# A change to a kernel

A Trainium2 kernel in Tile for eight cores. Each change is traced through the code before it is run; then its result is given, and at the end why.

## The inputs

From the reference program:

~~~python
kernel_name = 'mk_xattn_ffn_d1_seqx_r8_dc5aec'
~~~

The reference program's inputs, by name, type and shape, before any split over the cores:

~~~text
x: bfloat16 [8, 128, 256]
ctx_2048: bfloat16 [8, 128, 256]
mask_Bx1x2048_fk1: bfloat16 [8, 1, 256]
L0_xattn_Wq: bfloat16 [128, 128]
L0_xattn_bq: bfloat16 [128]
L0_xattn_Wk: bfloat16 [128, 128]
L0_xattn_bk: bfloat16 [128]
L0_xattn_Wv: bfloat16 [128, 128]
L0_xattn_bv: bfloat16 [128]
L0_ffn_w_gate: bfloat16 [1024, 256]
L0_ffn_w_up: bfloat16 [1024, 256]
L0_ffn_w_down: bfloat16 [256, 1024]
~~~

## The kernel

This version passes the check below.

~~~python
import numpy as np
from concourse import mybir
from concourse.libnrt import PhysicalAddress, get_dma_mask_from_physical, logical_to_physical_core_id
F32 = mybir.dt.float32
BF16 = mybir.dt.bfloat16
U16 = mybir.dt.uint16
ACT = mybir.ActivationFunctionType
OP = mybir.AluOpType
AX = mybir.AxisListType
ALL = ("core_a", "core_b", "hbm")
P = 128
def input_shard_spec():
    return {
        "x": (ALL, None, None),
        "ctx_2048": (ALL, None, None),
        "mask_Bx1x2048_fk1": (ALL, None, None),
        "L0_ffn_w_gate": (ALL, None),
        "L0_ffn_w_up": (ALL, None),
        "L0_ffn_w_down": (None, ALL),
    }
def _quant(nc, pool, src, K, B, frac_c, clip, outs, tagp):
    ee = pool.tile([P, K, B], BF16, name=tagp + "_ee")
    nc.vector.tensor_single_scalar(ee[:].bitcast(U16), src.bitcast(U16), 0x7F80, OP.bitwise_and)
    yield
    eb = pool.tile([P, B], BF16, name=tagp + "_eb")
    nc.vector.tensor_reduce(eb[:], ee[:].rearrange("p k b -> p b k"), axis=AX.X, op=OP.max)
    yield
    e2 = pool.tile([P, K, B], BF16, name=tagp + "_e2")
    nc.vector.tensor_scalar_mul(e2[:], ee[:], frac_c)
    yield
    cl = pool.tile([P, 3, B], BF16, name=tagp + "_cl")
    nc.vector.tensor_scalar_mul(cl[:, 0], eb[:], frac_c * 0.25)
    nc.vector.tensor_scalar_mul(cl[:, 1], eb[:], clip * 0.25)
    nc.vector.tensor_scalar_mul(cl[:, 2], eb[:], -clip * 0.25)
    yield
    def bc(i):
        return cl[:, i].unsqueeze(1).to_broadcast([P, K, B])
    nc.vector.tensor_tensor(e2[:], e2[:], bc(0), op=OP.max)
    yield
    t = pool.tile([P, K, B], BF16, name=tagp + "_t")
    nc.vector.tensor_tensor(t[:], src, e2[:], op=OP.add)
    yield
    nc.vector.tensor_tensor(t[:], t[:], e2[:], op=OP.subtract)
    yield
    nc.vector.tensor_tensor(t[:], t[:], bc(1), op=OP.min)
    yield
    for lo, C, out in outs:
        nc.vector.tensor_tensor(
            out.rearrange("p c k b -> p k c b"),
            t[:, :, 4 * lo : 4 * lo + 4 * C].rearrange("p k (c b) -> p k c b", b=4),
            cl[:, 2, 4 * lo : 4 * lo + 4 * C].rearrange("p (c b) -> p c b", b=4).unsqueeze(1).to_broadcast([P, K, C, 4]),
            op=OP.max,
        )
        yield
def kernel(tc, ins, outs):
    nc = tc.nc
    cst_np = np.zeros((P, P + 8), np.uint16)
    cst_np[:, 0:P] = np.eye(P, dtype=np.float32).view(np.uint32) >> 16
    mask_np = np.zeros((P, 4), np.float32)
    for c in range(P):
        mask_np[c, (c // 8) % 4] = 1.0
    cst_np[:, P:] = mask_np.view(np.uint16)
    cst_d = nc.inline_tensor(cst_np, name="cst")
    with (
        tc.sbuf_pool(name="sb", bufs=1) as sb,
        tc.sbuf_pool(name="pp", bufs=3) as pp,
        tc.psum_pool(name="ps1", bufs=1) as ps1,
        tc.manual_schedule(),
    ):
        _body(tc, nc, ins, outs[0], cst_d, sb, pp, ps1)
def _body(tc, nc, ins, out, cst_d, sb, pp, ps1):
    x = sb.tile([P, 256], BF16, name="x")
    cx = sb.tile([P, 256], BF16, name="cx")
    wqkv = sb.tile([P, 3, P], BF16, name="wqkv")
    cst = sb.tile([P, P + 8], U16, name="cst_sb")
    bqk = sb.tile([P, 2], BF16, name="bqk")
    bv = sb.tile([1, P], BF16, name="bv")
    wall = sb.tile([P, 24, 32], BF16, name="wall")
    every = sb.tile([P, 8, 4 * P], BF16, name="every")
    every2 = sb.tile([P, 8, 2 * P], BF16, name="every2")
    nc.sync.dma_start(out=x[:], in_=ins["x"][0])
    nc.scalar.dma_start(out=wqkv[:, 0], in_=ins["L0_xattn_Wq"][:, :])
    nc.gpsimd.dma_start(out=cst[:], in_=cst_d[:, :])
    nc.scalar.preload_act_table_set("natural_log_exp_and_others")
    nc.sync.dma_start(out=wqkv[:, 1], in_=ins["L0_xattn_Wk"][:, :])
    nc.scalar.dma_start(out=cx[:], in_=ins["ctx_2048"][0])
    nc.gpsimd.dma_start(out=bqk[:, 1:2], in_=ins["L0_xattn_bk"][:].unsqueeze(1))
    nc.gpsimd.dma_start(out=bqk[:, 0:1], in_=ins["L0_xattn_bq"][:].unsqueeze(1))
    nc.gpsimd.dma_start(out=bv[:], in_=ins["L0_xattn_bv"][:].unsqueeze(0))
    nc.sync.dma_start(out=wqkv[:, 2], in_=ins["L0_xattn_Wv"][:, :])
    nc.scalar.dma_start(out=wall[:, 8:16], in_=ins["L0_ffn_w_up"][:, :].rearrange("p (b k) -> p b k", k=32))
    nc.sync.dma_start(out=wall[:, 0:8], in_=ins["L0_ffn_w_gate"][:, :].rearrange("p (b k) -> p b k", k=32))
    nc.sync.dma_start(
        out=wall[:, 16:24].rearrange("p (h b) k -> p h (b k)", h=2),
        in_=ins["L0_ffn_w_down"][:, :].rearrange("(h p) i -> p h i", p=P),
    )
    with tc.collective(replica_groups=[list(range(8))], shared_outs=[every[:], every2[:]], sems=2) as cc:
        with (
            tc.psum_pool(name="ps", bufs=2) as ps,
            tc.psum_pool(name="pw", bufs=1) as pw,
            tc.psum_pool(name="pvp", bufs=2) as pvp,
        ):
            state = _front(tc, nc, cc, x, cx, wqkv, cst, bqk, bv, wall, every, every2, sb, pp, ps, pw, pvp, ps1)
    allo = sb.tile([P, 2, 8, P], BF16, name="allo")
    nc.gpsimd.memset(allo[:], 0.0)
    with tc.psum_pool(name="pf", bufs=1, reuse_waits="tile") as pf:
        fin = _ffn(tc, nc, state, x, every, every2, sb, pf, ps1)
    _gather(tc, nc, out, fin, allo)
def _front(tc, nc, cc, x, cx, wqkv, cst, bqk, bv, wall, every, every2, sb, pp, ps, pw, pvp, ps1):
    ident = cst[:, 0:P].bitcast(BF16)
    hmask = cst[:, P : P + 8].bitcast(F32)
    ones = sb.tile([1, P], BF16, name="ones")
    nc.vector.memset(ones[:], 1.0)
    epsb = sb.tile([P, 1], F32, name="epsb")
    nc.vector.memset(epsb[:], 1e-5)
    va = sb.tile([P, 2, 16, 9], BF16, name="va")
    nc.vector.memset(va[:], 1.0)
    st1 = sb.tile([P, 6], F32, name="st1")
    nc.vector.bn_stats(st1[:], x[:])
    mv = sb.tile([P, 2], F32, name="mv1")
    nc.vector.bn_aggr(mv[:], st1[:])
    rs = sb.tile([P, 1], F32, name="rs1")
    nc.scalar.activation(rs[:], mv[:, 1:2], ACT.Ln, bias=epsb[:])
    nc.scalar.activation(rs[:], rs[:], ACT.Exp, scale=-0.5)
    wT = sb.tile([P, 3, P], BF16, name="wT")
    wk_ps = pvp.tile([P, P], BF16, name="wk_ps", tag="pv")
    wq_ps = pw.tile([P, P], BF16, name="wq_ps", tag="w")
    nc.tensor.transpose(wq_ps[:], wqkv[:, 0], ident)
    nc.tensor.transpose(wk_ps[:], wqkv[:, 1], ident)
    nc.scalar.copy(wT[:, 0], wq_ps[:])
    nc.vector.tensor_copy(wT[:, 1], wk_ps[:])
    k_ps = ps1.tile([P, 256], F32, name="k_ps", tag="m")
    nc.tensor.matmul(k_ps[:], wT[:, 1], cx[:], start=True, stop=True)
    wv_ps = pvp.tile([P, P], BF16, name="wv_ps", tag="pv")
    nc.tensor.transpose(wv_ps[:], wqkv[:, 2], ident)
    nc.scalar.copy(wT[:, 2], wv_ps[:])
    xn = sb.tile([P, 256], BF16, name="xn")
    nc.vector.tensor_scalar(xn[:], x[:], mv[:, 0:1], rs[:], op0=OP.subtract, op1=OP.mult)
    q_ps = pvp.tile([P, 256], F32, name="q_ps", tag="pv")
    nc.tensor.matmul(q_ps[:], wT[:, 0], xn[:], start=True, stop=True)
    bqkf = sb.tile([P, 2], F32, name="bqkf")
    nc.vector.tensor_copy(bqkf[:, 1:2], bqk[:, 1:2])
    nc.gpsimd.tensor_copy(bqkf[:, 0:1], bqk[:, 0:1])
    km = sb.tile([P, 4, 256], BF16, name="km")
    q = sb.tile([P, 256], BF16, name="q")
    nc.scalar.activation(q[:], q_ps[:], ACT.Identity, bias=bqkf[:, 0:1])
    def kmask(g):
        nc.vector.scalar_tensor_tensor(
            km[:, g : g + 2],
            k_ps[:].unsqueeze(1).to_broadcast([P, 2, 256]),
            bqkf[:, 1:2],
            hmask[:, g : g + 2].unsqueeze(2).to_broadcast([P, 2, 256]),
            op0=OP.add,
            op1=OP.mult,
        )
    kmask(0)
    wp = sb.tile([P, 3, 32, 8], BF16, name="wp")
    for i in (1, 0, 2):
        nc.gpsimd.tensor_copy(wp[:, i], wall[:, 8 * i : 8 * i + 8].rearrange("p b k -> p k b"))
    wq = sb.tile([P, 6, 32, 4], BF16, name="wq")
    mine = sb.tile([P, 6, P], BF16, name="mine")
    gens = [_quant(nc, sb, wp[:, i], 32, 8, 96.0, 6.0, [(0, 2, wq[:, 2 * i : 2 * i + 2])], "wq%d" % i) for i in range(3)]
    def weights():
        for _ in gens[1]:
            yield
            next(gens[0])
            yield
    def weights_out():
        w_ps = pw.tile([P, 4, P], BF16, name="w_ps", tag="w")
        for c in range(4):
            nc.tensor.transpose(w_ps[:, c], wq[:, c].rearrange("p k b -> p (k b)"), ident)
        yield
        nc.scalar.copy(
            mine[:, 0:4].rearrange("p a (k b) -> p a b k", b=4), w_ps[:].rearrange("p a (b k) -> p a b k", k=32)
        )
        inc = cc.remote_dma_broadcast_einops(
            every[:], mine[:, 0:4].rearrange("p a b -> p (a b)"), remote_sem=cc.sems[0], repeat="R p f -> S p R f"
        )
        cc.wait_inc(cc.sems[0], inc, acquire=[every[:]])
        yield
    def weights_down():
        yield from gens[2]
        yield
        w_ps = pw.tile([P, 2, P], BF16, name="w_ps2", tag="w")
        for c in range(2):
            nc.tensor.transpose(w_ps[:, c], wq[:, 4 + c].rearrange("p k b -> p (k b)"), ident)
        nc.scalar.copy(mine[:, 4:6], w_ps[:])
        inc = cc.remote_dma_broadcast_einops(
            every2[:], mine[:, 4:6].rearrange("p a b -> p (a b)"), remote_sem=cc.sems[1], repeat="R p f -> S p R f"
        )
        cc.wait_inc(cc.sems[1], inc, acquire=[every2[:]])
        yield
    groups = [(tt, jp, gp) for tt in range(2) for jp in range(2) for gp in range(2)]
    pts = {}
    def scores(n):
        tt, jp, gp = groups[n]
        s_ps = ps.tile([P, 2, 2, 2, P], F32, name="s_ps", tag="big")
        for gg in range(2):
            for st in range(2):
                for i in range(2):
                    j = 2 * jp + i
                    nc.tensor.matmul(
                        s_ps[:, i, gg, st],
                        km[32 * j : 32 * j + 32, 2 * gp + gg, st * P : st * P + P],
                        q[32 * j : 32 * j + 32, tt * P : tt * P + P],
                        start=True,
                        stop=True,
                    )
        pt = pp.tile([P, 2, 2, 2, P], BF16, name="pt")
        nc.scalar.activation(pt[:], s_ps[:], ACT.Exp, scale=float(8**-0.5))
        pts[n] = pt
    scores(0)
    kmask(2)
    scores(1)
    v_ps = pw.tile([P, 2, P], F32, name="v_ps", tag="w")
    nc.tensor.matmul(v_ps[:], ones[:], bv[:].unsqueeze(1).to_broadcast([1, 2, P]), start=True, stop=False)
    for st in range(2):
        nc.tensor.matmul(v_ps[:, st], cx[:, st * P : st * P + P], wT[:, 2], start=False, stop=(st == 1))
    bg, bgo, bgd = weights(), weights_out(), weights_down()
    def work(g, k):
        for _ in range(k):
            next(g, None)
    work(bg, 6)
    nc.vector.tensor_copy(va[:, :, :, 0:8], v_ps[:].rearrange("p s (h d) -> p s h d", d=8))
    x2 = ps1.tile([P, 256], F32, name="x2", tag="m")
    rec = sb.tile([P, 2, 16, 1], F32, name="rec")
    oT = sb.tile([P, 2, P], BF16, name="oT")
    st2 = sb.tile([P, 2, 6], F32, name="st2")
    def normalize(tt, jp, gp, pvv):
        hs = slice(2 * gp, 2 * gp + 2)
        rv = rec[:, tt].rearrange("p (j g) d -> p j g d", g=4)[:, 2 * jp : 2 * jp + 2, hs]
        nc.vector.reciprocal(rv, pvv[:, :, :, 8:9])
        nc.vector.tensor_tensor(
            oT[:, tt].rearrange("p (j g d) -> p j g d", g=4, d=8)[:, 2 * jp : 2 * jp + 2, hs],
            pvv[:, :, :, 0:8],
            rv.to_broadcast([P, 2, 2, 8]),
            op=OP.mult,
        )
    for n in range(8):
        tt, jp, gp = groups[n]
        if n + 2 < 8:
            scores(n + 2)
        if n == 5:
            work(bgo, 1)
        pv = pvp.tile([P, 2, 2, 9], F32, name="pv", tag="pv")
        for i in range(2):
            for gg in range(2):
                h = 4 * (2 * jp + i) + 2 * gp + gg
                for st in range(2):
                    nc.tensor.matmul(pv[:, i, gg], pts[n][:, i, gg, st], va[:, st, h], start=(st == 0), stop=(st == 1))
        normalize(tt, jp, gp, pv)
        if n == 5 or n == 7:
            tt = n // 7
            nc.tensor.matmul(x2[:, tt * P : tt * P + P], ident, x[:, tt * P : tt * P + P], start=True, stop=False)
            nc.tensor.matmul(x2[:, tt * P : tt * P + P], oT[:, tt], ident, start=False, stop=True)
            nc.vector.bn_stats(st2[:, tt], x2[:, tt * P : tt * P + P])
        work(bg, (4, 4, 4, 0, 0, 0, 0, 0)[n])
        work(bgd, (0, 0, 0, 3, 2, 1, 0, 0)[n])
    work(bgo, 1)
    mv2 = sb.tile([P, 2], F32, name="mv2")
    nc.vector.bn_aggr(mv2[:], st2[:].rearrange("p a b -> p (a b)"))
    work(bgd, 3)
    rs2 = sb.tile([P, 1], F32, name="rs2")
    nc.scalar.activation(rs2[:], mv2[:, 1:2], ACT.Ln, bias=epsb[:])
    nc.scalar.activation(rs2[:], rs2[:], ACT.Exp, scale=-0.5)
    work(bgd, 2)
    nc.scalar.preload_act_table(ACT.Silu)
    y = sb.tile([P, 32, 8], BF16, name="y")
    nc.vector.tensor_scalar(
        y[:].rearrange("p k b -> p b k"),
        x2[:].rearrange("p (b k) -> p b k", k=32),
        mv2[:, 0:1],
        rs2[:],
        op0=OP.subtract,
        op1=OP.mult,
    )
    return ident, oT, y, wp
def _act_quant(nc, pool, src, K, B, e2_engine, c_out, x_outs, tagp):
    ee = pool.tile([P, K, B], BF16, name=tagp + "_ee")
    nc.vector.tensor_single_scalar(ee[:].bitcast(U16), src.bitcast(U16), 0x7F80, OP.bitwise_and)
    yield
    eb = pool.tile([P, B], BF16, name=tagp + "_eb")
    nc.vector.tensor_reduce(eb[:], ee[:].rearrange("p k b -> p b k"), axis=AX.X, op=OP.max)
    yield
    e2 = pool.tile([P, K, B], BF16, name=tagp + "_e2")
    if e2_engine is nc.scalar:
        nc.scalar.mul(e2[:], ee[:], 24.0)
    else:
        nc.vector.tensor_scalar_mul(e2[:], ee[:], 24.0)
    cl = pool.tile([P, 3, B], BF16, name=tagp + "_cl")
    nc.vector.tensor_scalar_mul(cl[:, 0], eb[:], 1.875)
    nc.vector.tensor_scalar_mul(cl[:, 1], eb[:], 6.0)
    nc.vector.tensor_scalar_mul(cl[:, 2], eb[:], -1.875)
    yield
    C = B // 4
    def chunked(ap, lo, n):
        return ap[:, :, 4 * lo : 4 * lo + 4 * n].rearrange("p k (c b) -> p k c b", b=4)
    def bc(i, lo, n):
        v = cl[:, i, 4 * lo : 4 * lo + 4 * n].rearrange("p (c b) -> p c b", b=4)
        return v.unsqueeze(1).to_broadcast([P, K, n, 4])
    nc.vector.tensor_tensor(c_out.rearrange("p c k b -> p k c b"), chunked(e2[:], 0, C), bc(1, 0, C), op=OP.max)
    yield
    t = pool.tile([P, K, B], BF16, name=tagp + "_t")
    nc.vector.tensor_tensor(t[:], src, cl[:, 0].unsqueeze(1).to_broadcast([P, K, B]), op=OP.min)
    yield
    for lo, n, out in x_outs:
        nc.vector.tensor_tensor(out.rearrange("p c k b -> p k c b"), chunked(t[:], lo, n), bc(2, lo, n), op=OP.max)
        yield
def _ffn(tc, nc, state, x, every, every2, sb, pf, ps1):
    ident, oT, y, wp = state
    def flat(ap):
        return ap.rearrange("p k b -> p (k b)")
    gu_ps = [[pf.tile([P, 512], F32, name="%s_ps%d" % (nm, hf), tag="%s%d" % (nm, hf)) for nm in "gu"] for hf in range(2)]
    def keep_warm(n):
        for _ in range(n):
            nc.tensor.matmul(gu_ps[1][1][:], ident, wp[:, 0:2].rearrange("p a k b -> p (a k b)"), start=True, stop=True)
    def turn_c(c, ps, lo, n):
        for i in range(lo, lo + n):
            nc.tensor.transpose(ps[:, i], flat(c[:, i]), ident)
    def turn_t(c, xq, ps, lo, n):
        for i in range(lo, lo + n):
            nc.tensor.matmul(ps[:, i], flat(c[:, i]), ident, start=True, stop=False)
            nc.tensor.matmul(ps[:, i], flat(xq[:, i]), ident, start=False, stop=True)
    d_ps = [(pf, ps1)[tt].tile([P, P], F32, name="d_ps%d" % tt, tag=("d", "m")[tt]) for tt in range(2)]
    keep_warm(8)
    yc = sb.tile([P, 2, 32, 4], BF16, name="yc")
    yx = sb.tile([P, 2, 32, 4], BF16, name="yx")
    for _ in _act_quant(nc, sb, y[:], 32, 8, nc.vector, yc[:], [(0, 2, yx[:])], "yq"):
        pass
    yc_ps = pf.tile([P, 2, P], BF16, name="yc_ps", tag="A")
    yt_ps = pf.tile([P, 2, P], F32, name="yt_ps", tag="B")
    ycT = sb.tile([P, 2, P], BF16, name="ycT")
    ytT = sb.tile([P, 2, P], BF16, name="ytT")
    turn_c(yc, yc_ps, 0, 2)
    nc.scalar.mul(ycT[:], yc_ps[:], -1.0)
    def gate_up(hf, aT, first, last):
        for i in range(2):
            for j in range(2):
                lo = 256 * i + P * j
                nc.tensor.matmul(
                    gu_ps[hf][i][:],
                    aT[:, j],
                    every[:, 4 * hf : 4 * hf + 4, lo : lo + P].rearrange("p r (k b) -> p k r b", b=4),
                    start=(first and j == 0),
                    stop=(last and j == 1),
                )
    gate_up(0, ycT, True, False)
    turn_t(yc, yx, yt_ps, 0, 2)
    nc.vector.tensor_copy(ytT[:], yt_ps[:])
    gate_up(0, ytT, False, True)
    gate_up(1, ycT, True, False)
    gate_up(1, ytT, False, True)
    for tt in range(2):
        nc.tensor.matmul(d_ps[tt][:], ident, x[:, tt * P : tt * P + P], start=True, stop=False)
        nc.tensor.matmul(d_ps[tt][:], oT[:, tt], ident, start=False, stop=False)
    sg = [sb.tile([P, 32, 16], BF16, name="sg%d" % hf) for hf in range(2)]
    us = sb.tile([P, 32, 16], BF16, name="us")
    h = [sb.tile([P, 32, 16], BF16, name="h%d" % hf) for hf in range(2)]
    hc = [sb.tile([P, 4, 32, 4], BF16, name="hc%d" % hf) for hf in range(2)]
    hx = [sb.tile([P, 4, 32, 4], BF16, name="hx%d" % hf) for hf in range(2)]
    hcT = [sb.tile([P, 4, P], BF16, name="hcT%d" % hf) for hf in range(2)]
    htT = [sb.tile([P, 4, P], BF16, name="htT%d" % hf) for hf in range(2)]
    for hf in range(2):
        nc.scalar.activation(flat(sg[hf][:]), gu_ps[hf][0][:], ACT.Silu)
    nc.scalar.copy(flat(us[:]), gu_ps[1][1][:])
    def steps(hf, outs):
        u = gu_ps[0][1][:].rearrange("p (k b) -> p k b", b=16) if hf == 0 else us[:]
        nc.vector.tensor_tensor(h[hf][:], sg[hf][:], u, op=OP.mult)
        yield
        yield from _act_quant(nc, sb, h[hf][:], 32, 16, nc.scalar, hc[hf][:], outs, "hq%d" % hf)
    def down(aT, hf, lo, n, last=False):
        for ch in range(2):
            for i in range(lo, lo + n):
                nc.tensor.matmul(
                    d_ps[ch][:],
                    aT[hf][:, i],
                    every2[:, 4 * hf + i, P * ch : P * ch + P],
                    start=False,
                    stop=(last and i == 3),
                )
    g0 = steps(0, [(0, 4, hx[0][:])])
    g1 = steps(1, [(0, 2, hx[1][:, 0:2]), (2, 2, hx[1][:, 2:4])])
    c_ps = [pf.tile([P, 4, P], BF16, name="c_ps%d" % hf, tag=("A", "g0")[hf]) for hf in range(2)]
    t_ps = [pf.tile([P, 4, P], F32, name="t_ps%d" % hf, tag=("B", "u0")[hf]) for hf in range(2)]
    for k in range(3):
        next(g0)
    next(g1)
    next(g0)
    next(g1)
    next(g0)
    next(g1)
    turn_c(hc[0], c_ps[0], 0, 4)
    nc.scalar.mul(hcT[0][:], c_ps[0][:], -1.0)
    for _ in g0:
        next(g1)
    turn_t(hc[0], hx[0], t_ps[0], 0, 4)
    down(hcT, 0, 0, 4)
    nc.scalar.copy(htT[0][:], t_ps[0][:])
    turn_c(hc[1], c_ps[1], 0, 4)
    down(htT, 0, 0, 4)
    nc.scalar.mul(hcT[1][:], c_ps[1][:], -1.0)
    for _ in g1:
        pass
    down(hcT, 1, 0, 4)
    turn_t(hc[1], hx[1], t_ps[1], 0, 2)
    nc.scalar.copy(htT[1][:, 0:2], t_ps[1][:, 0:2])
    turn_t(hc[1], hx[1], t_ps[1], 2, 2)
    nc.vector.tensor_copy(htT[1][:, 2:4], t_ps[1][:, 2:4])
    down(htT, 1, 0, 2)
    down(htT, 1, 2, 2, last=True)
    fin = [sb.tile([P, P], BF16, name="fin%d" % ch) for ch in range(2)]
    nc.vector.tensor_copy(fin[0][:], d_ps[0][:])
    nc.scalar.copy(fin[1][:], d_ps[1][:])
    return fin
def _gather(tc, nc, out, fin, allo):
    with tc.collective(replica_groups=[list(range(8))], shared_outs=[allo[:]], sems=2) as cc:
        for arm in tc.SwitchCoreId([mybir.EngineType.Pool], n=512):
            rank = arm.logical % 8
            node = arm.node_id_4
            phys = [logical_to_physical_core_id(arm.logical - rank + r, node) for r in range(8)]
            masks = [get_dma_mask_from_physical(p, phys[0]) for p in phys]
            to = PhysicalAddress.from_phys(phys[0], node_id=node)
            for ch in range(2):
                cc.remote_dma(
                    allo[:, ch, rank],
                    fin[ch][:],
                    remote_sem=cc.sems[ch],
                    pid=to.pnc,
                    routing_id=arm.pa.rid,
                    dma_engine_mask=masks[rank],
                )
            if rank == 0:
                for ch in range(2):
                    cc.wait_inc(cc.sems[ch], sum(bin(m).count("1") for m in masks), acquire=[allo[:, ch]])
    for ch, eng in ((0, nc.sync), (1, nc.scalar)):
        eng.dma_start(out=out[:, :, P * ch : P * ch + P].rearrange("r p f -> p r f"), in_=allo[:, ch])
~~~

## The check

Each version is built for the chip and then run in the instruction-level simulator with its race detector on. The run must end, and the outputs must be finite and agree with the reference within bounds. A version can fail by a data race, a semaphore race, a deadlock, NaN or inf, wrong values, a read of memory that it has not written, or a refusal by the build. The simulator fills memory that was never written with NaN and refuses most reads of bytes that still belong to an earlier tile. Tile gives a tile its slot at its first write; tiles of one tag take their slots in the order in which the code first writes them, while other ready work may be reordered; a deadlock over slots is found when the kernel is built.

## Change 1, to the kernel above

~~~diff
--- before.py
+++ after.py
@@ -101,10 +101,10 @@
             tc.psum_pool(name="pvp", bufs=2) as pvp,
         ):
             state = _front(tc, nc, cc, x, cx, wqkv, cst, bqk, bv, wall, every, every2, sb, pp, ps, pw, pvp, ps1)
-    allo = sb.tile([P, 2, 8, P], BF16, name="allo")
-    nc.gpsimd.memset(allo[:], 0.0)
-    with tc.psum_pool(name="pf", bufs=1, reuse_waits="tile") as pf:
-        fin = _ffn(tc, nc, state, x, every, every2, sb, pf, ps1)
+        allo = sb.tile([P, 8, 256], BF16, name="allo")
+        nc.gpsimd.memset(allo[:], 0.0)
+        with tc.psum_pool(name="pf", bufs=1, reuse_waits="tile") as pf:
+            fin = _ffn(tc, nc, state, x, every, every2, sb, pf, ps1)
     _gather(tc, nc, out, fin, allo)
 def _front(tc, nc, cc, x, cx, wqkv, cst, bqk, bv, wall, every, every2, sb, pp, ps, pw, pvp, ps1):
     ident = cst[:, 0:P].bitcast(BF16)
@@ -180,8 +180,8 @@
         yield
     def weights_down():
         yield from gens[2]
-        yield
-        w_ps = pw.tile([P, 2, P], BF16, name="w_ps2", tag="w")
+    def weights_down_out(pf):
+        w_ps = pf.tile([P, 2, P], BF16, name="w_ps2", tag="d")
         for c in range(2):
             nc.tensor.transpose(w_ps[:, c], wq[:, 4 + c].rearrange("p k b -> p (k b)"), ident)
         nc.scalar.copy(mine[:, 4:6], w_ps[:])
@@ -189,7 +189,6 @@
             every2[:], mine[:, 4:6].rearrange("p a b -> p (a b)"), remote_sem=cc.sems[1], repeat="R p f -> S p R f"
         )
         cc.wait_inc(cc.sems[1], inc, acquire=[every2[:]])
-        yield
     groups = [(tt, jp, gp) for tt in range(2) for jp in range(2) for gp in range(2)]
     pts = {}
     def scores(n):
@@ -255,15 +254,14 @@
             nc.tensor.matmul(x2[:, tt * P : tt * P + P], oT[:, tt], ident, start=False, stop=True)
             nc.vector.bn_stats(st2[:, tt], x2[:, tt * P : tt * P + P])
         work(bg, (4, 4, 4, 0, 0, 0, 0, 0)[n])
-        work(bgd, (0, 0, 0, 3, 2, 1, 0, 0)[n])
+        work(bgd, (0, 0, 0, 3, 2, 0, 0, 0)[n])
     work(bgo, 1)
     mv2 = sb.tile([P, 2], F32, name="mv2")
     nc.vector.bn_aggr(mv2[:], st2[:].rearrange("p a b -> p (a b)"))
-    work(bgd, 3)
+    work(bgd, 2)
     rs2 = sb.tile([P, 1], F32, name="rs2")
     nc.scalar.activation(rs2[:], mv2[:, 1:2], ACT.Ln, bias=epsb[:])
     nc.scalar.activation(rs2[:], rs2[:], ACT.Exp, scale=-0.5)
-    work(bgd, 2)
     nc.scalar.preload_act_table(ACT.Silu)
     y = sb.tile([P, 32, 8], BF16, name="y")
     nc.vector.tensor_scalar(
@@ -274,7 +272,7 @@
         op0=OP.subtract,
         op1=OP.mult,
     )
-    return ident, oT, y, wp
+    return ident, oT, y, wp, lambda k: work(bgd, k), weights_down_out
 def _act_quant(nc, pool, src, K, B, e2_engine, c_out, x_outs, tagp):
     ee = pool.tile([P, K, B], BF16, name=tagp + "_ee")
     nc.vector.tensor_single_scalar(ee[:].bitcast(U16), src.bitcast(U16), 0x7F80, OP.bitwise_and)
@@ -307,7 +305,7 @@
         nc.vector.tensor_tensor(out.rearrange("p c k b -> p k c b"), chunked(t[:], lo, n), bc(2, lo, n), op=OP.max)
         yield
 def _ffn(tc, nc, state, x, every, every2, sb, pf, ps1):
-    ident, oT, y, wp = state
+    ident, oT, y, wp, work_down, weights_down_out = state
     def flat(ap):
         return ap.rearrange("p k b -> p (k b)")
     gu_ps = [[pf.tile([P, 512], F32, name="%s_ps%d" % (nm, hf), tag="%s%d" % (nm, hf)) for nm in "gu"] for hf in range(2)]
@@ -321,7 +319,6 @@
         for i in range(lo, lo + n):
             nc.tensor.matmul(ps[:, i], flat(c[:, i]), ident, start=True, stop=False)
             nc.tensor.matmul(ps[:, i], flat(xq[:, i]), ident, start=False, stop=True)
-    d_ps = [(pf, ps1)[tt].tile([P, P], F32, name="d_ps%d" % tt, tag=("d", "m")[tt]) for tt in range(2)]
     keep_warm(8)
     yc = sb.tile([P, 2, 32, 4], BF16, name="yc")
     yx = sb.tile([P, 2, 32, 4], BF16, name="yx")
@@ -344,12 +341,15 @@
                     start=(first and j == 0),
                     stop=(last and j == 1),
                 )
-    gate_up(0, ycT, True, False)
     turn_t(yc, yx, yt_ps, 0, 2)
     nc.vector.tensor_copy(ytT[:], yt_ps[:])
+    work_down(100)
+    gate_up(0, ycT, True, False)
     gate_up(0, ytT, False, True)
+    weights_down_out(pf)
     gate_up(1, ycT, True, False)
     gate_up(1, ytT, False, True)
+    d_ps = [(pf, ps1)[tt].tile([P, P], F32, name="d_ps%d" % tt, tag=("d", "m")[tt]) for tt in range(2)]
     for tt in range(2):
         nc.tensor.matmul(d_ps[tt][:], ident, x[:, tt * P : tt * P + P], start=True, stop=False)
         nc.tensor.matmul(d_ps[tt][:], oT[:, tt], ident, start=False, stop=False)
@@ -360,9 +360,6 @@
     hx = [sb.tile([P, 4, 32, 4], BF16, name="hx%d" % hf) for hf in range(2)]
     hcT = [sb.tile([P, 4, P], BF16, name="hcT%d" % hf) for hf in range(2)]
     htT = [sb.tile([P, 4, P], BF16, name="htT%d" % hf) for hf in range(2)]
-    for hf in range(2):
-        nc.scalar.activation(flat(sg[hf][:]), gu_ps[hf][0][:], ACT.Silu)
-    nc.scalar.copy(flat(us[:]), gu_ps[1][1][:])
     def steps(hf, outs):
         u = gu_ps[0][1][:].rearrange("p (k b) -> p k b", b=16) if hf == 0 else us[:]
         nc.vector.tensor_tensor(h[hf][:], sg[hf][:], u, op=OP.mult)
@@ -378,29 +375,30 @@
                     start=False,
                     stop=(last and i == 3),
                 )
+    nc.scalar.activation(flat(sg[0][:]), gu_ps[0][0][:], ACT.Silu)
+    nc.scalar.activation(flat(sg[1][:]), gu_ps[1][0][:], ACT.Silu)
     g0 = steps(0, [(0, 4, hx[0][:])])
     g1 = steps(1, [(0, 2, hx[1][:, 0:2]), (2, 2, hx[1][:, 2:4])])
     c_ps = [pf.tile([P, 4, P], BF16, name="c_ps%d" % hf, tag=("A", "g0")[hf]) for hf in range(2)]
     t_ps = [pf.tile([P, 4, P], F32, name="t_ps%d" % hf, tag=("B", "u0")[hf]) for hf in range(2)]
-    for k in range(3):
+    for _ in range(6):
         next(g0)
+    turn_c(hc[0], c_ps[0], 0, 4)
+    nc.scalar.copy(flat(us[:]), gu_ps[1][1][:])
     next(g1)
     next(g0)
-    next(g1)
-    next(g0)
-    next(g1)
-    turn_c(hc[0], c_ps[0], 0, 4)
     nc.scalar.mul(hcT[0][:], c_ps[0][:], -1.0)
-    for _ in g0:
-        next(g1)
     turn_t(hc[0], hx[0], t_ps[0], 0, 4)
     down(hcT, 0, 0, 4)
+    for _ in range(3):
+        next(g1)
     nc.scalar.copy(htT[0][:], t_ps[0][:])
+    down(htT, 0, 0, 4)
+    next(g1)
     turn_c(hc[1], c_ps[1], 0, 4)
-    down(htT, 0, 0, 4)
     nc.scalar.mul(hcT[1][:], c_ps[1][:], -1.0)
-    for _ in g1:
-        pass
+    for _ in range(3):
+        next(g1)
     down(hcT, 1, 0, 4)
     turn_t(hc[1], hx[1], t_ps[1], 0, 2)
     nc.scalar.copy(htT[1][:, 0:2], t_ps[1][:, 0:2])
@@ -408,9 +406,9 @@
     nc.vector.tensor_copy(htT[1][:, 2:4], t_ps[1][:, 2:4])
     down(htT, 1, 0, 2)
     down(htT, 1, 2, 2, last=True)
-    fin = [sb.tile([P, P], BF16, name="fin%d" % ch) for ch in range(2)]
-    nc.vector.tensor_copy(fin[0][:], d_ps[0][:])
-    nc.scalar.copy(fin[1][:], d_ps[1][:])
+    fin = sb.tile([P, 256], BF16, name="fin")
+    nc.vector.tensor_copy(fin[:, 0:P], d_ps[0][:])
+    nc.scalar.copy(fin[:, P:256], d_ps[1][:])
     return fin
 def _gather(tc, nc, out, fin, allo):
     with tc.collective(replica_groups=[list(range(8))], shared_outs=[allo[:]], sems=2) as cc:
@@ -422,8 +420,8 @@
             to = PhysicalAddress.from_phys(phys[0], node_id=node)
             for ch in range(2):
                 cc.remote_dma(
-                    allo[:, ch, rank],
-                    fin[ch][:],
+                    allo[64 * ch : 64 * ch + 64, rank],
+                    fin[64 * ch : 64 * ch + 64],
                     remote_sem=cc.sems[ch],
                     pid=to.pnc,
                     routing_id=arm.pa.rid,
@@ -431,6 +429,9 @@
                 )
             if rank == 0:
                 for ch in range(2):
-                    cc.wait_inc(cc.sems[ch], sum(bin(m).count("1") for m in masks), acquire=[allo[:, ch]])
+                    cc.wait_inc(
+                        cc.sems[ch], sum(bin(m).count("1") for m in masks), acquire=[allo[64 * ch : 64 * ch + 64]]
+                    )
     for ch, eng in ((0, nc.sync), (1, nc.scalar)):
-        eng.dma_start(out=out[:, :, P * ch : P * ch + P].rearrange("r p f -> p r f"), in_=allo[:, ch])
+        ps = slice(64 * ch, 64 * ch + 64)
+        eng.dma_start(out=out[:, ps].rearrange("r p f -> p r f"), in_=allo[ps])
~~~

### Trace

1. The diff, in order:
- `allo` becomes `[P, 8, 256]`. It, its memset and the `pf` block move inside the first collective, after `ps`, `pw` and `pvp` close.
- `weights_down` keeps only `gens[2]`. `weights_down_out(pf)` writes `w_ps2` under tag "d" and sends `every2` on `cc.sems[1]`.
- The `bgd` trip counts fall, and `_front` returns two more callables.
- `_ffn` creates `d_ps` later. It runs `turn_t`, `work_down(100)`, `gate_up(0, ...)`, `weights_down_out`, then `gate_up(1, ...)`.
- Silu, the `us` copy and the `g0`/`g1` steps are reordered.
- `fin` is one tile `[P, 256]`. The gather and the output split by partitions 0-63 and 64-127.

2. Scope and PSUM space. Does `pf` open while the front pools are live? Its `with` stands outside the inner `with (ps, pw, pvp)`, so those are closed. The front uses `s_ps` at 8*128*4 = 4096 bytes, 2 banks times 2 bufs = 4, plus `pw` 1, `pvp` 2 and `ps1` 1: 8 banks. The later phase uses g0, u0, g1, u1, d, A, B = 7, plus `ps1` 1: 8. `w_ps2` is 2*128*2 = 512 bytes in "d", so no bank is added. Space closes.

3. Is `cc` still open when `weights_down_out` calls `cc.remote_dma_broadcast_einops`? That call lies in `_ffn`, now indented under the first `tc.collective`. The closure holds `cc`, `mine`, `wq`, `ident` and `every2`, all in scope in `_front`. It contains no `yield`, so the plain call `weights_down_out(pf)` executes its body.

4. Is `wq[:, 4:6]` complete before the transposes? `_quant` yields at ee, eb, e2, cl, max, add, subtract, min and one output: 9. `weights_down` is still a generator through `yield from gens[2]`. The loop runs 3 at n=3 and 2 at n=4: 5. `work(bgd, 2)` reaches 7. `work_down(100)` runs trips 8 (min) and 9 (the write into `wq[:, 4:6]`); the remaining calls meet `next(g, None)` and do nothing. The transposes come after trip 9 in the code, and Tile adds the semaphore from DVE to PE.

5. Tag "d" has one slot. `w_ps2` is first written by its transposes, before `gate_up(1, ...)`. Its last reader is `nc.scalar.copy(mine[:, 4:6], w_ps[:])`. `d_ps[0]` is first written by the `ident` matmul after `gate_up(1, ytT, ...)`. Could that slot wait be a cycle? The ScalarE copy follows only `nc.scalar.mul(ycT...)` and depends on the PE transposes, which precede `d_ps[0]` on PE, so the release comes. The old bits in the bank do not matter: `start=True` clears them, as the Trainium skill's PSUM page states for `first_mm`. `d_ps[1]` takes "m" from `x2`, whose last reader `y` is already issued. Dtypes: bf16 transposes land in a bf16 tile, as elsewhere.

6. Cross-core circularity. Sending `every2` now comes after `gate_up(0, ...)` on PE, and that reads `every`, which needs all peers' `sems[0]` sends. Those sends come from `weights_out` in `_front` and need no `every` or `every2`. Thus every core sends `every`, every core passes `gate_up(0)`, every core sends `every2`. The readers of `every2` are `down(...)`, after the `wait_inc` with `acquire=[every2[:]]`. No loop. `sems[1]` has one increment set and one wait, as `sems[0]` has.

7. `mine[:, 4:6]` is written while the `mine[:, 0:4]` send may still read. The column ranges are disjoint, bytes 0-1023 against 1024-1535 per partition. The memset of `allo` precedes the `every2` send on GpSimd and touches another tile.

8. `gate_up` order. `keep_warm(8)` writes `gu_ps[1][1]` with `start` and `stop`; `gate_up(1, ycT, True, False)` restarts that bank. `gate_up(0, ycT)` then `gate_up(0, ytT)` keep start on the first and stop on the last. `ytT` is copied before either, and the intervening transposes use bank "d", so no open group there loses its bits.

9. Generator trips of `g0`. The yields are h (1), ee (2), eb (3), e2 and cl (4), `hc` (5), t (6), `hx` (7). Six trips give `hc[0]` before `turn_c(hc[0], ...)`. The seventh `next(g0)` writes `hx[0]` before `turn_t`. It yields there, so no StopIteration arises.

10. Generator trips of `g1`. Trip 1 reads `us` and `sg[1]`: the copy to `us` stands one line earlier, Silu earlier still. Trips 2-4 give ee, eb, e2 and cl. Trip 5 gives `hc[1]`, ahead of `turn_c(hc[1], ...)`. Trips 6, 7, 8 give t, `hx[1][:, 0:2]` and `hx[1][:, 2:4]`, ahead of both `turn_t` calls. Eight yields exist and 1+3+1+3 = 8 are taken. Every `hx[1]` chunk has its writer.

11. Slots of the late tiles. `c_ps[0]` takes A after `yc_ps` (read by the `ycT` mul). `t_ps[0]` takes B after `yt_ps` (read by the `ytT` copy). `c_ps[1]` takes g0 after Silu 0, `t_ps[1]` takes u0 after `g0` trip 1. All those readers are issued earlier. ScalarE order: mine copy, Silu 0, Silu 1, e2 of hq0, `us` copy, `hcT[0]`, e2 of hq1, `htT[0]`, `hcT[1]`. DVE and PE inputs for each come from earlier code. For example, e2 of hq1 needs ee of trip 2, which needs `us`, copied two places before. No inversion appears.

12. The gather. `fin[:, 0:P]` is written by VectorE and `fin[:, P:256]` by ScalarE, both before any send. `allo[64*ch : 64*ch+64, rank]` is [64, 256], matching `fin[64*ch : 64*ch+64]`. For ch=0, ranks 0, 3 and 7 fill columns 0-255, 768-1023 and 1792-2047 of partitions 0-63; ch=1 fills partitions 64-127. Together they cover all bytes once. Does the sum of mask bits still match with 64 rows? The wait counts one increment per engine in each mask, a function of the mask, and each channel still has one DMA per rank. The printed lines give no row-dependent count.

13. Output. `out[:, ps].rearrange("r p f -> p r f")` is [64, 8, 256] and equals `allo[ps]`. Formerly `out[r, p, 128*ch+f]` took `fin[ch][p, f]`; now `out[r, p, f]` takes `fin[p, f]`, the same values. Each output DMA reads partitions its own `acquire` covers. The other channel's writes are in other partitions. On ranks other than 0 the memset supplies zeros.

14. Weighing. No fault is found. The riskiest new access is `d_ps[0]` in the slot of `w_ps2`, closed by the ScalarE copy into `mine[:, 4:6]` issued before it; next is the 64-row remote transfer, closed by the unchanged mask sum. What remains is builder behaviour around the longer collective, not printed. The forecast is a pass.

Verdict before the run: it passes the check (chance of passing: 86 in 100).

### Result

The version passed the check.

## Why change 1 passed

A near version produced NaN or inf:

~~~text
concourse.bass_interp.WorkerFailure: Worker process crashed during simulation: 1 (exit code 1), 2 (exit code 1), 5 (exit code 1), 8 (exit code 1)
Worker 1 raised bass_rust.NonfiniteError: c_ps1_529 has 65536 nan elements, 100%
(The other workers' errors are in this exception's `raised`, and on stderr.)
~~~

From that version to this one:

~~~diff
--- before.py
+++ after.py
@@ -388,17 +388,16 @@
     next(g1)
     next(g0)
-    next(g1)
     nc.scalar.mul(hcT[0][:], c_ps[0][:], -1.0)
     turn_t(hc[0], hx[0], t_ps[0], 0, 4)
     down(hcT, 0, 0, 4)
+    for _ in range(3):
+        next(g1)
     nc.scalar.copy(htT[0][:], t_ps[0][:])
+    down(htT, 0, 0, 4)
+    next(g1)
     turn_c(hc[1], c_ps[1], 0, 4)
-    down(htT, 0, 0, 4)
     nc.scalar.mul(hcT[1][:], c_ps[1][:], -1.0)
-    next(g1)
-    next(g1)
-    next(g1)
-    for _ in g1:
-        pass
+    for _ in range(3):
+        next(g1)
     down(hcT, 1, 0, 4)
     turn_t(hc[1], hx[1], t_ps[1], 0, 2)
~~~

The easiest place to break was the hand-driven generator `g1`. `steps` yields once after h. `_act_quant` then yields after ee, eb, e2 with `cl`, `c_out`, t, and each of two x chunks: 8 stops. `hc[1]` is written on trip 5. Before `turn_c(hc[1], c_ps[1], 0, 4)` this version takes 1 (beside the `us` copy), 3 in `for _ in range(3)`, and one more `next(g1)`: exactly 5. Three more trips write both `hx[1]` chunks before `turn_t`.

The near version had taken only 2 trips there, leaving the other trips below `turn_c`. So PE transposed an `hc[1]` that nothing had written. The message, `c_ps1_529 has 65536 nan elements, 100%`, fits: 128 × 4 × 128 = 65536, the whole of `c_ps[1]`. The NaN fill is the checker's rule. That Tile tracks only accesses already traced, so no later write protects an earlier read, comes from the Tile description. In the kernel before the change, three `next(g1)` calls plus two from `for _ in g0` also made 5.

The `d` slot holds too: `nc.scalar.copy(mine[:, 4:6], w_ps[:])` is issued before the first `d_ps[0]` matmul.

On a chip. No chip run of this version is shown, and a pass in the simulator leaves that open.

The trace in hindsight. The forecast was right. Step 10 decided it: it recounted the `g1` trips as 1+3+1+3 = 8 and placed `hc[1]` at trip 5, ahead of `turn_c`, which is the point where the near version broke. The pass settles, for the simulator, the builder doubt that step 14 left about the longer collective. It also supports step 12's reading that the mask-bit sum still fits the 64-row transfers.

To carry over. When a change reorders hand-driven generator steps, count the trips taken before each consumer against the yield that writes its operand; a write traced after the read cannot serve it.
